# A change to a kernel

A Trainium2 kernel in Tile. Each change is traced through the code before it is run; then its result is given, and at the end why.

## The inputs

From the reference program:

~~~python
kernel_name = 'mk_conv_attn_hybrid_d4_conv_nchw128_5daa79'
~~~

The reference program's inputs, by name, type and shape:

~~~text
x: float32 [4, 128, 48, 48]
L0_conv_ln1_g: float32 [128]
L0_conv_ln1_b: float32 [128]
L0_conv_in_proj_w: float32 [512, 128]
L0_conv_conv_w: float32 [256, 1, 3, 3]
L0_conv_conv_b: float32 [256]
L0_conv_x_proj_w: float32 [4, 40, 256]
L0_conv_dt_w: float32 [4, 256, 8]
L0_conv_dt_b: float32 [4, 256]
L0_conv_A_logs: float32 [4, 256, 16]
L0_conv_Ds: float32 [4, 256]
L0_conv_outn_g: float32 [256]
L0_conv_outn_b: float32 [256]
L0_conv_out_proj_w: float32 [128, 256]
L1_conv_w_off: float32 [27, 128, 3, 3]
L1_conv_b_off: float32 [27]
L1_conv_weight: float32 [128, 128, 3, 3]
L1_conv_gamma: float32 [128]
L1_conv_beta: float32 [128]
L1_conv_run_mean: float32 [128]
L1_conv_run_var: float32 [128]
L2_attn_tok_W: float32 [128, 128]
L2_attn_tok_b: float32 [128]
L2_attn_ln1_g: float32 [8, 128]
L2_attn_ln1_b: float32 [8, 128]
L2_attn_Wq: float32 [8, 128, 128]
L2_attn_bq: float32 [8, 128]
L2_attn_Wk: float32 [8, 128, 128]
L2_attn_bk: float32 [8, 128]
L2_attn_Wv: float32 [8, 128, 128]
L2_attn_bv: float32 [8, 128]
L2_attn_Wo: float32 [8, 128, 128]
L2_attn_bo: float32 [8, 128]
L2_attn_ln2_g: float32 [8, 128]
L2_attn_ln2_b: float32 [8, 128]
L2_attn_W1: float32 [8, 128, 512]
L2_attn_b1: float32 [8, 512]
L2_attn_W2: float32 [8, 512, 128]
L2_attn_b2: float32 [8, 128]
L2_attn_proj: float32 [8, 44, 16]
L2_attn_enc_lin_W: float32 [128, 10]
L2_attn_enc_lin_b: float32 [10]
L2_attn_dec_lin_W: float32 [10, 128]
L2_attn_dec_lin_b: float32 [128]
L2_ffn_gate_w: float32 [64, 128]
L2_ffn_gate_b: float32 [64]
L2_ffn_weight1: float32 [64, 129, 512]
L2_ffn_weight2: float32 [64, 513, 128]
L3_attn_qkv_w: float32 [384, 128]
L3_attn_qkv_b: float32 [384]
L3_attn_out_w: float32 [128, 128]
L3_attn_out_b: float32 [128]
L3_ffn_gate_w: float32 [64, 128]
L3_ffn_gate_b: float32 [64]
L3_ffn_weight1: float32 [64, 129, 512]
L3_ffn_weight2: float32 [64, 513, 128]
~~~

## The kernel

This version passes the check below. Parts that the changes do not touch are left out, as marked.

~~~python
from contextlib import ExitStack
import numpy as np
import concourse.bass as bass
import concourse.tile as tile
from concourse import mybir
from concourse.masks import make_identity
F32 = mybir.dt.float32
I32 = mybir.dt.int32
AF = mybir.ActivationFunctionType
ALU = mybir.AluOpType
AX = mybir.AxisListType
PSUM = bass.MemoryType.PSUM
DRAM = bass.MemoryType.DRAM
P = 128
NB = 4
C = 128
HW = 48
L = HW * HW
NT = L // P
BLK = 384
NBLK = L // BLK
G3 = BLK // P
DI = 256
ND = DI // P
NS = 16
NR = 8
NK = 4
CH = 768
NCH = L // CH
TAPS = 9
TW = HW + 3
TROWS = TW * TW
NOFF = 3 * TAPS
NL = 8
NH2 = 8
DH2 = 16
# ... lines 37 to 42 stand in the diff
NE = 64
HID = 512
NHC = HID // P
TOPK = 8
EG = 4
# ... lines 48 to 55 left out
class Env:
    def __init__(self, ctx, tc):
        self.tc, self.nc = tc, tc.nc
        nc = self.nc
        self.const = ctx.enter_context(tc.tile_pool(name="const", bufs=1))
        self.ident = self.const.tile([P, P], F32, name="ident")
        make_identity(nc, self.ident)
# ... lines 63 to 69 left out
PIECES = [
# ... lines 71 to 75 left out
CT = 512
HBUF = 3
HB = BLK // 2
def _layer0(ctx, env, dr, io, table, offs):
    nc, tc, ident = env.nc, env.tc, env.ident
    cp = ctx.enter_context(tc.tile_pool(name="l0c", bufs=1))
    wp = ctx.enter_context(tc.tile_pool(name="l0w", bufs=1))
    sp = ctx.enter_context(tc.tile_pool(name="l0s", bufs=2))
    ps = ctx.enter_context(tc.tile_pool(name="l0p", bufs=2, space=PSUM))
    pf = ctx.enter_context(tc.tile_pool(name="l0f", bufs=1, space=PSUM))
    pu = ctx.enter_context(tc.tile_pool(name="l0u", bufs=1, space=PSUM))
    py = ctx.enter_context(tc.tile_pool(name="l0y", bufs=1, space=PSUM))
    def load(name, shape):
        t = cp.tile(shape, F32, name=name)
        nc.sync.dma_start(t, io[name])
        return t
    banks = []
    def psum(*shape):
        if banks:
            banks.append(banks.pop(0))
            pool, name = banks[-1]
            return pool.tile(list(shape), F32, name=name, tag=name)
        return pf.tile(list(shape), F32, name="pf", tag="pf")
# ... lines 99 to 116 left out
    nc.vector.reduce_sum(dsum, Ds, axis=AX.X)
# ... lines 118 to 135 left out
    b0 = py.tile([P, CT], F32, name="b0")
# ... lines 137 to 176 left out
    def before(im, j):
        cols = bass.ts(j, BLK)
        t = {}
        def fetch():
            t["xb"] = sp.tile([P, BLK], F32, name="xb")
# ... lines 182 to 185 left out
                nc.tensor.transpose(pt[:, g, :], t["xb"][:, bass.ts(g, P)], ident)
# ... lines 187 to 262 left out
    def prepare(x, before_it):
# ... lines 264 to 279 left out
        def projected(s):
            nc.scalar.copy(t["xd"][:, bass.ts(s, BLK)], t.pop("pp"))
            if s == CH // BLK - 1:
                x.rows = dr.tile([NS, CH], F32, name="rows", bufs=2)
                nc.sync.dma_start(x.rows, t["xd"][NR : NR + NS, :])
# ... lines 285 to 301 left out
        def parts(s, d):
# ... lines 303 to 306 left out
            bias = dtb[:, d, k : k + 1]
# ... lines 308 to 433 left out
        tt = ps.tile([P, 2, DI], F32, name="ps", tag="ps")
# ... lines 435 to 489 left out
        cols = bass.ts(j, BLK)
# ... lines 491 to 495 left out
                t["xb"] = sp.tile([P, CH], F32, name="rB", bufs=3)[:, :BLK]
# ... lines 497 to 499 left out
                t["xb"] = sp.tile([P, BLK], F32, name="xb")
# ... lines 501 to 559 left out
            nc.vector.tensor_add(t["xb"], t["xb"], t.pop("po"))
            nc.gpsimd.tensor_copy(rows_of(pads[0], j), by_row(t["xb"]))
# ... lines 562 to 564 left out
                nc.tensor.transpose(pt[:, g, :], t["xb"][:, bass.ts(g, P)], ident)
# ... lines 566 to 599 left out
    def offsets(im, j):
        t = {}
        def own(*shape):
# ... lines 603 to 607 left out
        def rows(i):
# ... lines 609 to 626 left out
            nc.vector.tensor_copy(ft, t.pop("pt"))
# ... lines 628 to 650 left out
    pieces = [Piece(images[b], *p) for b in range(NB) for p in PIECES]
    def step_of(g):
        return (pieces[g // NS], g % NS) if 0 <= g < len(pieces) * NS else None
    def do(part, g, *rest):
        if step_of(g):
            part(*step_of(g), *rest)
# ... lines 657 to 664 left out
    with tc.manual_schedule(engines=ORDERED):
# ... lines 666 to 685 left out
        for g in range(len(pieces) * NS + 2):
# ... lines 687 to 690 left out
            if (p, n) == (0, 5) and b < NB:
# ... lines 692 to 695 left out
                cols = [lambda d=d, j=j: columns(d, j) for j in range(NCH) for d in range(ND)]
# ... lines 697 to 740 left out
def _positions_of(ctx, env, io, offs, index, corners):
    nc, tc = env.nc, env.tc
    cp = ctx.enter_context(tc.tile_pool(name="l1c", bufs=1))
    sp = ctx.enter_context(tc.tile_pool(name="l1s", bufs=2))
    grid = cp.tile([P, 2, NT, TAPS], F32, name="grid")
    nc.sync.dma_start(grid, io["l1_grid"])
    for b in range(NB):
# ... lines 748 to 775 left out
        wq = sp.tile([P, NT, TAPS, 4], F32, name="wq")
# ... lines 777 to 783 left out
def normed_T(env, sp, ps, src, mean, rstd, i0, out, scale=1.0, bias=None):
    nc = env.nc
    xn = sp.tile([P, G3, C], F32, name="xn", tag="xn")
    for g in range(G3):
        i = i0 + g
        nc.vector.tensor_scalar(
            xn[:, g, :],
            src[:, i, :],
            mean[:, i : i + 1],
            rstd[:, i : i + 1],
            op0=ALU.subtract,
            op1=ALU.mult,
        )
    pt = ps.tile([P, BLK], F32, name="pt", tag="ps")
    for g in range(G3):
        nc.tensor.transpose(pt[:, bass.ts(g, P)], xn[:, g, :], env.ident)
    if bias is None:
        nc.scalar.copy(out, pt)
    else:
        nc.scalar.activation(out, pt, AF.Identity, bias=bias, scale=scale)
# ... lines 804 to 806 left out
NBL = NB * NBLK
LAG = 9
FLAG = LAG + 3
AHEAD = 3
WAHEAD = 4
HOLES = 17
NG = 6
# ... lines 814 to 820 stand in the diff
    cp = ctx.enter_context(tc.tile_pool(name="l2c", bufs=1))
    wp = ctx.enter_context(tc.tile_pool(name="l2w", bufs=2))
# ... lines 823 to 829 stand in the diff
        nc.sync.dma_start(t, io[name])
        return t
    def psum(*shape):
        return ps.tile(list(shape), F32, name="psum", tag="ps")
    cols = load("l2_cols", [P, NL, NCOL])
# ... lines 835 to 842 stand in the diff
    dec_b = cp.tile([P, 1, C], F32, name="dec_b")
    nc.sync.dma_start(dec_b[:, 0, :], io["l2_dec_b"].to_broadcast([P, C]))
    tok_w = load("l2_tok_w", [P, C])
    tok_b = bp.tile([P, 1, C], F32, name="v")
    nc.sync.dma_start(tok_b[:, 0, :], io["l2_tok_b"].to_broadcast([P, C]))
    full = cp.tile([P, P], F32, name="full")
# ... lines 849 to 861 stand in the diff
        mv = sp.tile([P, NT, nc.vector.BN_AGGR_DIM], F32, name="mv", bufs=20)
        rstd = sp.tile([P, NT], F32, name="rstd", bufs=20)
        return mv, rstd
    def measure(st, b, j, i0=None):
        i0 = j * G3 if i0 is None else i0
# ... lines 867 to 871 left out
    def finish(st, t0, t1):
        mv, rstd = st
        r = rstd[:, t0:t1]
        nc.vector.tensor_scalar_add(r, mv[:, t0:t1, 1], 1e-5)
        nc.gpsimd.tensor_tensor(r, r, env.half[:, : t1 - t0], ALU.pow)
    def normed(st, b, j, engine, name, i0=None):
# ... lines 878 to 880 left out
        if engine is nc.scalar:
            own = slice(i0, i0 + G3)
            shift = sp.tile([P, G3], F32, name="shift")
            nc.vector.scalar_tensor_tensor(
                shift, mv[:, own, 0], -1.0, rstd[:, own], op0=ALU.mult, op1=ALU.mult
            )
            for g in range(G3):
                nc.scalar.activation(
                    xn[:, g, :],
                    h[:, b * NT + j * G3 + g, :],
                    AF.Identity,
                    bias=shift[:, g : g + 1],
                    scale=rstd[:, i0 + g : i0 + g + 1],
                )
            return xn
        for g in range(G3):
            i = j * G3 + g
            engine.tensor_scalar(
# ... lines 899 to 903 left out
                op1=ALU.mult,
            )
        return xn
    def transposed(xn, pt):
        for g in range(G3):
            nc.tensor.transpose(pt[:, bass.ts(g, P)], xn[:, g, :], ident)
    w_parts = [
        wp.tile([P, DFF], F32, name="w1"),
# ... lines 912 to 918 stand in the diff
    conv_w += [w_parts[1][:, t, :] for t in range(4)] + [w_parts[2]]
    for t in range(TAPS):
# ... lines 921 to 928 stand in the diff
    nc.scalar.sqrt(var, var)
    nc.vector.reciprocal(var, var)
    nc.vector.tensor_mul(scale, scale, var)
    nc.vector.tensor_mul(mean, mean, scale)
    nc.vector.tensor_sub(shift, shift, mean)
    for t in range(TAPS):
        nc.vector.tensor_mul(conv_w[t], conv_w[t], scale)
    pe = bp.tile([P, NT, C], F32, name="dk")
    nc.scalar.dma_start(pe, io["l2_pe"])
    nc.gpsimd.tensor_add(pe, pe, tok_b.to_broadcast([P, NT, C]))
# ... lines 939 to 941 left out
    class Sampled:
        def __init__(self, n):
            self.n = n
            self.b, self.j = divmod(n, NBLK)
            own = slice(n * G3, (n + 1) * G3)
            self.idx = sp.tile([P, G3 * TAPS], I32, name="idx")
            nc.sync.dma_start(self.idx, index[:, own, :].rearrange("p t k -> p (t k)"))
            self.wq = sp.tile([P, G3 * TAPS, 4], F32, name="wq4")
            nc.sync.dma_start(self.wq, corners[:, own, :, :].rearrange("p t k q -> p (t k) q"))
# ... lines 951 to 953 left out
        def gather(self, k):
            own = (self.n * G3 * TAPS + k) % (NG + NGT) - NG
            if own >= 0 and self.n * G3 * TAPS + k < NGTAPS:
                own = (NB - 1) * NT + own * 4
# ... lines 958 to 1024 left out
    def convolve(n):
# ... lines 1026 to 1031 left out
        steps = []
        for i in range(G3):
            steps += [lambda k=k: turn(k) for k in range(i * TAPS, (i + 1) * TAPS, 3)]
            steps.append(lambda i=i: sampled[n].out(i))
        return steps + [lambda: sampled.pop(n).done()]
    def embed(n):
        if not 0 <= n < NBL:
            return []
        b, j = divmod(n, NBLK)
        t = {}
        def norm():
            t["xn"] = normed(st0.pop(n), b, j, nc.scalar, "fn", 0)
        def turn():
            pt = psum(P, BLK)
            transposed(t["xn"], pt)
            t["xT"] = sp.tile([P, BLK], F32, name="uT", bufs=1)
            nc.scalar.copy(t["xT"], pt)
            t["pe"] = sp.tile([P, G3, C], F32, name="wqsq", bufs=1)
            nc.sync.dma_start(t["pe"], pos[:, j * G3 : (j + 1) * G3, :])
        def project():
            pp = psum(P, G3, C)
            for g in range(G3):
                nc.tensor.matmul(
                    pp[:, g, :], t["xT"][:, bass.ts(g, P)], tok_w, start=True, stop=True
                )
            nc.vector.tensor_add(h[:, at(b, j), :], pp, t["pe"])
            measure(st1[b], b, j)
            finish(st1[b], j * G3, (j + 1) * G3)
        return [norm, turn, project]
    def weights(i):
        def weight(name, shape):
# ... lines 1063 to 1069 stand in the diff
        w["rows"] = weight("rows", [1, 2, C])
        w["col"] = lambda c: cols[:, i, c : c + 1]
# ... lines 1072 to 1081 stand in the diff
        nc.tensor.matmul(pb, w["col"](BV), w["wo"], start=True, stop=True)
        nc.vector.tensor_add(rows[:, 0, :], rows[:, 0, :], pb)
        pb = psum(P, 2, C)
        nc.tensor.matmul(pb, ones, rows.rearrange("p r c -> p (r c)"), start=True, stop=True)
        w["bias"] = wp.tile([P, 2, C], F32, name="bias")
        nc.scalar.copy(w["bias"], pb)
    gathering = list(range(NBL))
    def spare():
        return nc.vector if gathering else nc.gpsimd
# ... lines 1091 to 1109 stand in the diff
            self.latent = i + 1 == NL // 2
            self.first = first
            self.second = [stats() for b in range(NB)]
            self.after = [stats() for b in range(NB)]
            self.image = [{} for b in range(NB)]
            self.block = {}
    def block(y, n):
        b, j = divmod(n, NBLK)
        return y.block.setdefault(n, {}), y.image[b], b, j
    def k0(y, n):
        t, s, b, j = block(y, n)
        engine = nc.scalar if gathering else nc.gpsimd
        t["xn"] = normed(y.first[b], b, j, engine, "kn")
        t["early"] = not gathering
        if not gathering:
            biased(y.w, 0, b, j)
    def k1(y, n):
        t, s, b, j = block(y, n)
        col = y.w["col"]
# ... lines 1129 to 1138 stand in the diff
        t["xT"] = sp.tile([P, BLK], F32, name="xT", bufs=LAG)
        nc.scalar.activation(
            t["xT"],
            pt,
            AF.Identity,
            bias=col(LN1B),
            scale=col(LN1G),
            accum_out=s["xs"][:, j : j + 1],
# ... lines 1147 to 1154 stand in the diff
        dk, v = s["dk"][2 * j // NBLK], s["v"][2 * j // NBLK]
        pv = psum(P, G3, C + NH2)
        for g in range(G3):
            a = bass.ts(g, P)
            nc.tensor.matmul(pv[:, g, :C], t["xT"][:, a], y.w["wv"], start=True, stop=True)
        for g in range(G3):
            a = bass.ts(g, P)
            nc.tensor.matmul(pv[:, g, C:], t["ksq"][:, a], sq_sum, start=True, stop=True)
# ... lines 1163 to 1257 stand in the diff
    def q3(y, n):
        t, s, b, j = block(y, n)
# ... lines 1260 to 1270 stand in the diff
        rd = sp.tile([P, G3 * NH2, 1], F32, name="rd")
        pnv = pn.rearrange("p g (h d) -> p (g h) d", d=VW)
        nc.vector.reciprocal(rd, pnv[:, :, DH2:])
        t["o"] = sp.tile([P, G3, C], F32, name="o", bufs=1)
        nc.vector.tensor_mul(
            t["o"].rearrange("p g (h d) -> p (g h) d", d=DH2),
            pnv[:, :, :DH2],
            rd.to_broadcast([P, G3 * NH2, DH2]),
        )
    def q4(y, n):
        t, s, b, j = block(y, n)
# ... lines 1282 to 1284 left out
        nc.scalar.copy(t["oT"], po)
    def q5(y, n):
        t, s, b, j = block(y, n)
        pp = psum(P, G3, C)
        for g in range(G3):
            nc.tensor.matmul(
                pp[:, g, :], t["oT"][:, bass.ts(g, P)], y.w["wo"], start=True, stop=True
# ... lines 1292 to 1294 left out
    def q6(y, n):
        t, s, b, j = block(y, n)
# ... lines 1297 to 1301 left out
    def f1(y, n):
        t, s, b, j = block(y, n)
        col = y.w["col"]
        pt = psum(P, BLK)
# ... lines 1306 to 1308 left out
    def f2(y, n):
# ... lines 1310 to 1313 left out
            nc.tensor.matmul(pg, y.w["w1"][:, bass.ts(f, P)], t["uT"], start=True, stop=True)
            nc.scalar.activation(t["gl"][:, f, :], pg, AF.Gelu, bias=y.w["col"](B1 + f))
    def f3(y, n):
# ... lines 1317 to 1338 left out
        pt = psum(P, BLK)
# ... lines 1340 to 1342 left out
    def m1(y, n):
        if not y.latent:
            return
        t, s, b, j = block(y, n)
# ... lines 1347 to 1349 left out
        nc.scalar.activation(t["z"], pz, AF.Gelu, bias=enc_b)
    def m2(y, n):
        if not y.latent:
            return
        t, s, b, j = block(y, n)
# ... lines 1355 to 1357 left out
        nc.vector.tensor_add(h[:, at(b, j), :], pp, dec_b.to_broadcast([P, G3, C]))
        measure(y.after[b], b, j)
    def m3(y, n):
        if not y.latent:
            return
        t, s, b, j = block(y, n)
# ... lines 1364 to 1366 left out
    def do(step, slot):
        if 0 <= slot < NL * NBL:
            i, n = divmod(slot, NBL)
            step(layers[i], n)
    pieces = []
    def whole(y, n):
        if n % NBLK == NBLK - 1:
# ... lines 1374 to 1380 stand in the diff
                pieces.pop(0)()
    with tc.manual_schedule(engines=ORDERED):
        fetch(0)
        for slot in range(-AHEAD, NL * NBL + FLAG + 3):
            i, n = divmod(slot, NBL)
            if 0 <= i < NL - 1 and n == max(FLAG + 4, NBL - AHEAD + 1):
                layers[i + 1] = Layer(i + 1, layers[i].after)
            if 0 <= i < NL - 1 and n == NBL - 2:
# ... lines 1389 to 1394 stand in the diff
                gathering.clear()
            total = len(early)
            passed = 0
            def one():
                nonlocal passed
                passed += 1
                while early and (total - len(early)) * HOLES < total * passed:
                    early.pop(0)()
                if gathering:
# ... lines 1404 to 1431 stand in the diff
            do(k3, slot)
            do(whole, slot)
            one()
            one()
            do(f0, slot - FLAG + 1)
            do(q5, slot - LAG - 1)
            some(1)
            one()
            do(q2, slot - LAG)
            some(1)
            one()
            do(m2, slot - FLAG - 2)
            do(q6, slot - LAG - 1)
            do(f4, slot - FLAG - 1)
            do(m3, slot - FLAG - 2)
# ... lines 1447 to 1453 stand in the diff
            nc.vector.tensor_add(T[:, at(b, j), :], t, th)
def experts(env, io, pre, T, out=None):
    with ExitStack() as ctx:
        _experts(ctx, env, io, pre, T, out)
def _experts(ctx, env, io, pre, T, final):
    nc, tc, ident = env.nc, env.tc, env.ident
    cp = ctx.enter_context(tc.tile_pool(name=pre + "c", bufs=1))
    wp = ctx.enter_context(tc.tile_pool(name=pre + "w", bufs=4))
    sp = ctx.enter_context(tc.tile_pool(name=pre + "s", bufs=2))
    ps = ctx.enter_context(tc.tile_pool(name=pre + "p", bufs=8, space=PSUM))
    w1_io, w2_io = io[pre + "w1"], io[pre + "w2"]
    npair = NB // 2
    def psum(*shape):
        return ps.tile(list(shape), F32, name="psum", tag="ps")
    gate_w = cp.tile([P, NE], F32, name="gate_w")
    nc.sync.dma_start(gate_w, io[pre + "gate_w"])
    gate_b = cp.tile([P, 1], F32, name="gate_b")
    for r in range(2):
        nc.sync.dma_start(gate_b[r * NE : (r + 1) * NE, :], io[pre + "gate_b"])
    b1 = cp.tile([NE, HID], F32, name="b1")
    nc.scalar.dma_start(b1, w1_io[:, C, :])
    b2 = cp.tile([NE, C], F32, name="b2")
    nc.scalar.dma_start(b2, w2_io[:, HID, :])
    xh = cp.tile([P, NB * NT, C], F32, name="xh")
    G = cp.tile([P, npair, L], F32, name="G")
    pooled = cp.tile([P, NE, QC], F32, name="pooled")
    nc.gpsimd.memset(pooled, 0.0)
    oT = cp.tile([P, NB, NE], F32, name="oT")
    image = [{} for b in range(NB)]
    def measure(b):
        t = image[b]
        def tiles(i0):
# ... lines 1486 to 1493 left out
            if i0 + G3 == NT:
                mean, rstd = t["mv"][:, :, 0], t["rstd"]
# ... lines 1496 to 1501 left out
    def gates(q):
        t = {}
        def norm(j):
            for r in range(2):
                b = 2 * q + r
                m = image[b]
                for g in range(G3):
                    i = j * G3 + g
                    src, dst = T[:, b * NT + i, :], xh[:, b * NT + i, :]
                    scale = m["rstd"][:, i : i + 1]
# ... lines 1512 to 1523 left out
        def turn(j):
            t[j] = []
            for r in range(2):
# ... lines 1527 to 1530 left out
                xT = sp.tile([P, BLK], F32, name=f"xT{r}")
# ... lines 1532 to 1551 left out
    def select(q):
        p = G[:, q, :]
        t = {}
        def largest():
            t["top"] = sp.tile([P, TOPK], F32, name="top")
            nc.vector.max(out=t["top"], in_=p)
            t["mx"] = sp.tile([P, 1], F32, name="mx")
            nc.vector.tensor_scalar_mul(t["mx"], t["top"][:, :1], -1.0)
# ... lines 1560 to 1596 left out
    class Group:
        def __init__(self, e0):
            self.e0 = e0
            self.w1 = wp.tile([P, EG, HID], F32, name="w1")
            nc.sync.dma_start(self.w1, w1_io[e0 : e0 + EG, :C, :].rearrange("e d f -> d e f"))
            self.w2 = wp.tile([P, EG, NHC, C], F32, name="w2")
# ... lines 1603 to 1605 left out
        def own(self, g):
# ... lines 1607 to 1654 left out
        pt = psum(P, BLK)
# ... lines 1656 to 1727 left out
KW = 512
UNIT_LAG = 3
def _layer3(ctx, env, io, T):
    nc, tc, ident = env.nc, env.tc, env.ident
    cp = ctx.enter_context(tc.tile_pool(name="l3c", bufs=1))
    bp = ctx.enter_context(tc.tile_pool(name="l3b", bufs=2))
    sp = ctx.enter_context(tc.tile_pool(name="l3s", bufs=2))
    ps = ctx.enter_context(tc.tile_pool(name="l3p", bufs=1, space=PSUM))
    pa = ctx.enter_context(tc.tile_pool(name="l3a", bufs=1, space=PSUM))
    pb = ctx.enter_context(tc.tile_pool(name="l3x", bufs=1, space=PSUM))
    po = ctx.enter_context(tc.tile_pool(name="l3o", bufs=1, space=PSUM))
    def load(name, shape):
        t = cp.tile(shape, F32, name=name)
        nc.sync.dma_start(t, io[name])
        return t
    def psum(*shape):
        return ps.tile(list(shape), F32, name="ps", tag="ps")
# ... lines 1745 to 1750 left out
    bias = cp.tile([P, 1, C], F32, name="bias")
# ... lines 1752 to 1761 left out
        def some(g0):
            if g0 == 0:
                t["st"] = sp.tile([P, NT, nc.vector.BN_STATS_DIM], F32, name="st")
                im.mv = sp.tile([P, NT, nc.vector.BN_AGGR_DIM], F32, name="mv")
                im.rstd = sp.tile([P, NT], F32, name="rstd")
                im.q = bp.tile([P, NP3, L], F32, name="q")
                im.k = bp.tile([P, NP3, L], F32, name="k")
            for g in range(g0, g0 + G3):
                nc.vector.bn_stats(out=t["st"][:, g, :], in_=im.T[:, g, :])
                nc.vector.bn_aggr(out=im.mv[:, g, :], in_=t["st"][:, g, :])
            if g0 + G3 == NT:
                nc.vector.tensor_scalar_add(im.rstd, im.mv[:, :, 1], 1e-5)
                nc.gpsimd.tensor_tensor(im.rstd, im.rstd, env.half[:, :NT], ALU.pow)
        return [lambda g0=g0: some(g0) for g0 in range(0, NT, G3)]
    def prepare(im, j):
# ... lines 1777 to 1790 left out
        def turn():
            own = im.T[:, j * G3 : (j + 1) * G3, :]
# ... lines 1793 to 1796 left out
            t["xT"] = sp.tile([P, BLK], F32, name="xT")
            nc.scalar.copy(t["xT"], pt)
        def project(s, p):
            pq = psum(P, BLK)
            nc.tensor.matmul(pq, w_qk[:, s, p, :], t["xT"], start=True, stop=True)
# ... lines 1802 to 1827 left out
    def largest(im, j):
        t = {}
        def part(i, s):
            n = (i + 1) * P
            at, end = s * KW, min(s * KW + KW, n)
            if s == 0:
                t["mx"] = sp.tile([P, 2, NP3, -(-L // KW)], F32, name="mx")
            sc = pa.tile([P, 2, NP3, KW], F32, name="sc")
            for p in range(NP3):
                for r in range(2):
                    r0 = r * 64 + p * DH3
                    rows = slice(r0, r0 + DH3)
# ... lines 1840 to 1846 left out
            if end == n:
                own = sc[:, :, :, n - P - at : n - at]
# ... lines 1849 to 1851 left out
            if end == n:
                top = sp.tile([P, 2, NP3], F32, name="top")
                nc.vector.reduce_max(top, t["mx"][:, :, :, : s + 1], axis=AX.X)
                for p in range(NP3):
                    neg = spread[p][:, i - j * G3, (1 - p) * DH3 :: 2 * DH3]
# ... lines 1857 to 1881 left out
    def scores(x, t):
        g0 = max(t - x.j * G3, 0)
        cols = slice(g0 * P, BLK)
        sc = pb.tile([P, 2, 512], F32, name="scT")
        for r in range(2):
            rows = slice(r * 64, r * 64 + 64)
# ... lines 1888 to 1896 left out
        if t >= x.j * G3:
            own = pT[:, :, g0 * P : (g0 + 1) * P]
# ... lines 1899 to 1908 left out
    def weighed(x, t):
        g0 = max(t - x.j * G3, 0)
        cols = slice(g0 * P, BLK)
# ... lines 1912 to 1960 left out
    with tc.manual_schedule(engines=ORDERED):
# ... lines 1962 to 1971 left out
        waiting, done, doing = [], [], []
        for i, x in enumerate(blocks):
# ... lines 1974 to 1985 left out
            for t in range(n):
# ... lines 1987 to 1994 left out
                waiting.append((x, t))
                if len(waiting) > UNIT_LAG:
                    y, s = waiting.pop(0)
# ... lines 1998 to 2012 left out
def program(tc, io, out):
    with ExitStack() as ctx:
        env = Env(ctx, tc)
        nc = tc.nc
        dr = ctx.enter_context(tc.tile_pool(name="dr", bufs=1, space=DRAM))
# ... lines 2018 to 2023 left out
        state = ctx.enter_context(tc.tile_pool(name="state", bufs=1))
        T = state.tile([P, NB * NT, C], F32, name="T")
# ... lines 2026 to 2029 left out
def positions(dim):
    inv = np.float32(1.0) / np.float32(10000.0) ** (
        np.arange(0, dim, 2, dtype=np.float32) / np.float32(dim)
    )
    s = np.arange(L, dtype=np.float32)[:, None] * inv[None, :].astype(np.float32)
    return np.sin(s), np.cos(s)
def constants():
    n, c = np.arange(L), np.arange(C)
    tap = np.arange(TAPS)
    grid = np.stack(
        [n[:, None] // HW + tap // 3 - 1, n[:, None] % HW + tap % 3 - 1]
# ... lines 2041 to 2050 stand in the diff
        "l2_sin": np.tile(np.repeat(sin, 2, axis=1), (1, NH2)).T * sign[:, None],
        "l2_cos": np.tile(np.repeat(cos, 2, axis=1), (1, NH2)).T,
        "l2_pe": np.concatenate(positions(C), axis=1).reshape(NT, P, C).transpose(1, 0, 2),
# ... lines 2054 to 2076 stand in the diff
        proj[:, h * DH2 : (h + 1) * DH2, h * NF : (h + 1) * NF] = l2["proj"].transpose(0, 2, 1)
    w_qk = np.zeros((C, 2, NP3, 2, 2, DH3), np.float32)
    wide = l3["qkv_w"][: 2 * C].T.reshape(C, 2, NP3, 2, DH3)
    for p in range(NP3):
        w_qk[:, :, p, :, p] = wide[:, :, p]
    w_qk = w_qk.reshape(C, 2, NP3, P)
    b_qk = np.zeros((2, NP3, 2, 2, DH3), np.float32)
    for p in range(NP3):
        b_qk[:, p, :, p] = l3["qkv_b"][: 2 * C].reshape(2, NP3, 2, DH3)[:, p]
        b_qk[1, p, :, 1 - p, 0] = 1.0
    b_qk = b_qk.reshape(2, NP3, P).transpose(2, 0, 1)
    o = {
        "x": i["x"].reshape(NB, C, L),
        "l0_ln_g": l0["ln1_g"][:, None],
        "l0_ln_b": l0["ln1_b"][:, None],
        "l0_ipT": l0["in_proj_w"].T,
        "l0_cw": l0["conv_w"].reshape(ND, P, TAPS).transpose(1, 0, 2),
# ... lines 2094 to 2097 left out
        "l0_Al": l0["A_logs"].reshape(NK, ND, P, NS).transpose(2, 1, 0, 3),
# ... lines 2099 to 2101 left out
        "l0_opT": l0["out_proj_w"].T.reshape(ND, P, C).transpose(1, 0, 2),
        "l1_woT": l1["w_off"].reshape(NOFF, C, TAPS)[perm].transpose(1, 2, 0),
        "l1_bo": l1["b_off"][perm][:, None],
        "l1_w": l1["weight"].reshape(C, C, TAPS).transpose(1, 2, 0),
# ... lines 2106 to 2109 left out
        "l2_cols": np.stack(cols, -1).transpose(1, 0, 2),
        "l2_rows": np.stack([l2["bo"], l2["b2"]], 1)[:, None],
        "l2_proj": proj,
        "l2_tok_w": l2["tok_W"],
        "l2_tok_b": l2["tok_b"][None],
        "l2_enc_w": l2["enc_lin_W"],
        "l2_enc_b": l2["enc_lin_b"][:, None],
        "l2_dec_w": l2["dec_lin_W"],
        "l2_dec_b": l2["dec_lin_b"][None],
        "l2_w1": l2["W1"],
        "l2_w2": l2["W2"].reshape(NL, DFF // P, P, C).transpose(0, 2, 1, 3),
        "l3_wqk": w_qk,
        "l3_bqk": b_qk,
        "l3_wv": l3["qkv_w"][2 * C :].T,
        "l3_v_b": l3["qkv_b"][2 * C :, None],
        "l3_owT": l3["out_w"].T,
        "l3_ob": l3["out_b"][None],
# ... lines 2127 to 2134 stand in the diff
        o[pre + "w1"] = i[name + "weight1"]
        o[pre + "w2"] = i[name + "weight2"]
    return o
def kernel(**inputs):
    from concourse import bacc
    from concourse.bass_utils import run_bass_kernel_spmd
    arrays = {**layout({k: np.asarray(v) for k, v in inputs.items()}), **constants()}
    arrays = {k: np.ascontiguousarray(v) for k, v in arrays.items()}
    nc = bacc.Bacc("TRN2", target_bir_lowering=False, num_devices=1)
    io = {
        k: nc.dram_tensor(k, v.shape, mybir.dt.from_np(v.dtype), kind="ExternalInput").ap()
# ... lines 2146 to 2151 left out
    return r.results[0]["out"].reshape(NB, C, HW, HW)
~~~

## The check

Each version is built for the chip and then run in the instruction-level simulator with its race detector on. The run must end, and the outputs must be finite and agree with the reference within bounds. A version can fail by a data race, a semaphore race, a deadlock, NaN or inf, wrong values, a read of memory that it has not written, or a refusal by the build. The simulator fills memory that was never written with NaN and refuses most reads of bytes that still belong to an earlier tile. Tile gives a tile its slot at its first write; tiles of one tag take their slots in the order in which the code first writes them, while other ready work may be reordered; a deadlock over slots is found when the kernel is built. The race detector takes semaphore waits and drains, with what follows from them, as order. Queue order serves between TensorE's matmuls and transposes, except in the row-tile case below; on another engine it does not order a compute instruction's write after an earlier compute instruction's read, whatever the distance. It also counts as data races, when nothing orders them, two engines on one PSUM bank and 32-partition quadrant, reads included; two matmuls from different row tiles of one tiling mode into one bank and quadrant; and two Pool instructions in which different Q7 cores both read or both write the same 16 partitions, the cores being counted from each operand's start partition. A wait on an engine's compute instruction covers its earlier compute instructions. Most reads of SBUF or PSUM bytes last written under another tensor's name are refused, padding included.

## Change 1, to the kernel above

~~~diff
--- before.py
+++ after.py
@@ -37,6 +37,9 @@
 NF = 44
 DFF = 512
 LAT = 10
+NRG = NH2 // 2
+PF = 2 * NF
+FW = 32
 FCH = -(-NH2 * NF // P)
 VW = DH2 + 1
 EPSF = 1e-4
@@ -814,7 +817,7 @@
 NGT = 4
 NGTAPS = 16 * G3 * TAPS
 EXP_LN = "natural_log_exp_and_others"
-LN1G, LN1B, BQ, BQS, BK, BKS, BV, LN2G, LN2B, B1 = range(10)
+LN1G, LN1B, BQ, BK, BV, LN2G, LN2B, B1 = range(8)
 NCOL = B1 + DFF // P
 def _layers12(ctx, env, io, table, index, corners, T):
     nc, tc, ident, ones = env.nc, env.tc, env.ident, env.ones_row
@@ -823,7 +826,8 @@
     bp = ctx.enter_context(tc.tile_pool(name="l2b", bufs=3))
     sp = ctx.enter_context(tc.tile_pool(name="l2s", bufs=2))
     dr = ctx.enter_context(tc.tile_pool(name="l2d", bufs=1, space=DRAM))
-    ps = ctx.enter_context(tc.tile_pool(name="l2p", bufs=7, space=PSUM))
+    ps = ctx.enter_context(tc.tile_pool(name="l2p", bufs=3, space=PSUM))
+    pfp = ctx.enter_context(tc.tile_pool(name="l2f", bufs=1, space=PSUM))
     pcp = ctx.enter_context(tc.tile_pool(name="l2pc", bufs=1, space=PSUM))
     def load(name, shape):
         t = cp.tile(shape, F32, name=name, bufs=1)
@@ -835,8 +839,7 @@
     cos = load("l2_cos", [P, L])
     sin = load("l2_sin", [P, L])
     sq_sum = load("l2_sqsum", [P, NH2])
-    own = load("l2_own", [P, FCH, NH2, VW])
-    eps_row = load("l2_eps", [1, NH2 * VW])
+    eps_col = load("l2_eps", [P, 2])
     enc_w = load("l2_enc_w", [P, LAT])
     enc_b = load("l2_enc_b", [LAT, 1])
     dec_w = load("l2_dec_w", [LAT, C])
@@ -849,13 +852,18 @@
     nc.vector.memset(full, EPSF)
     ones8 = cp.tile([NH2, P], F32, name="ones8")
     nc.vector.memset(ones8, 1.0)
-    e_bufs = [cp.tile([P, FCH * P], F32, name=f"e{n}") for n in range(G3)]
-    for e in e_bufs:
-        nc.gpsimd.memset(e[:, NF * NH2 :], 0.0)
+    RW = G3 * PF
+    e_all = cp.tile([P, (G3 - 1) * NF + FCH * G3 * P], F32, name="e")
+    nc.gpsimd.memset(e_all, 0.0)
+    e_own = bass.AP(
+        e_all.tensor,
+        e_all.offset,
+        [e_all.ap[0], (RW, NRG), (NF, 2 * G3), (G3, NF)],
+    )
+    wide = cp.tile([P, 2, FCH * P], F32, name="wide")
+    nc.gpsimd.memset(wide, 0.0)
     h = T
     kept = dr.tile([P, NB * NT, C], F32, name="kept")
-    def chunk(c):
-        return slice(c * P, min((c + 1) * P, NF * NH2))
     def at(b, j):
         return slice(b * NT + j * G3, b * NT + (j + 1) * G3)
     def stats():
@@ -912,7 +920,7 @@
         wp.tile([P, DFF // P, C], F32, name="w2"),
         wp.tile([P, C], F32, name="wo"),
     ]
-    for n in ("wq", "wk", "wqr", "wkr", "wv", "proj", "rows"):
+    for n in ("wq", "wk", "wv", "proj", "rows"):
         shape = {"proj": [P, NH2 * NF], "rows": [1, 2, C]}.get(n, [P, C])
         nc.gpsimd.memset(wp.tile(shape, F32, name=n), 0.0)
     conv_w = [w_parts[0][:, bass.ts(t, C)] for t in range(4)]
@@ -921,8 +929,8 @@
         nc.sync.dma_start(conv_w[t], io["l1_w"][:, t, :])
     shift = cp.tile([P, C], F32, name="shift1")
     nc.scalar.dma_start(shift, io["l1_beta"].to_broadcast([P, C]))
-    wide = bp.tile([P, 3, C], F32, name="v")
-    scale, mean, var = (wide[:, i, :] for i in range(3))
+    stat = bp.tile([P, 3, C], F32, name="v")
+    scale, mean, var = (stat[:, i, :] for i in range(3))
     for t, n in ((scale, "gamma"), (mean, "mean"), (var, "var")):
         nc.scalar.dma_start(t, io["l1_" + n].to_broadcast([P, C]))
     nc.vector.tensor_scalar_add(var, var, 1e-5)
@@ -1063,7 +1071,7 @@
             t = wp.tile(shape, F32, name=name)
             nc.sync.dma_start(t, io["l2_" + name][i])
             return t
-        w = {n: weight(n, [P, C]) for n in ("wq", "wk", "wqr", "wkr", "wv", "wo")}
+        w = {n: weight(n, [P, C]) for n in ("wq", "wk", "wv", "wo")}
         w["w1"] = weight("w1", [P, DFF])
         w["w2"] = weight("w2", [P, DFF // P, C])
         w["proj"] = weight("proj", [P, NH2 * NF])
@@ -1072,10 +1080,10 @@
         return w
     def prepare(w):
         nc.gpsimd.tensor_scalar_mul(w["proj"], w["proj"], DH2**-0.25)
-        w["wv17"] = wp.tile([P, NH2, VW], F32, name="wv17")
-        nc.gpsimd.memset(w["wv17"], 0.0)
+        w["wvp"] = wp.tile([P, 2, NRG, FW], F32, name="wvp")
+        nc.gpsimd.memset(w["wvp"], 0.0)
         nc.gpsimd.tensor_copy(
-            w["wv17"][:, :, :DH2], w["wv"].rearrange("p (h d) -> p h d", d=DH2)
+            w["wvp"][:, :, :, :DH2], w["wv"].rearrange("p (r s d) -> p s r d", s=2, d=DH2)
         )
         rows = w["rows"]
         pb = psum(1, C)
@@ -1091,19 +1099,37 @@
     def biased(w, r, b, j):
         hb = h[:, at(b, j), :]
         spare().tensor_add(hb, hb, w["bias"][:, r : r + 1, :].to_broadcast([P, G3, C]))
-    def rotated(w, name, b0, b1, xT, j):
+    def projected(w, name, bias, xT):
+        pa = psum(P, BLK)
+        nc.tensor.matmul(pa, w[name], xT, start=True, stop=True)
+        q = sp.tile([P, BLK], F32, name=name, bufs=1)
+        r = sp.tile([P, BLK], F32, name=name + "r", bufs=1)
+        sq = sp.tile([P, BLK], F32, name=name + "sq", bufs=1)
+        nc.scalar.activation(q, pa, AF.Identity, bias=bias)
+        nc.scalar.activation(sq, q, AF.Square)
+        for i in range(2):
+            nc.sync.dma_start(r[i::2, :], q[1 - i :: 2, :])
+        return q, r, sq
+    def rotated(q, r, j):
         a = bass.ts(j, BLK)
-        pa, pb = psum(P, BLK), psum(P, BLK)
-        nc.tensor.matmul(pa, w[name], xT, start=True, stop=True)
-        nc.tensor.matmul(pb, w[name + "r"], xT, start=True, stop=True)
-        q = sp.tile([P, BLK], F32, name=name, bufs=1)
-        r = sp.tile([P, BLK], F32, name="r")
-        sq = sp.tile([P, BLK], F32, name=name + "sq", bufs=1)
-        nc.vector.scalar_tensor_tensor(q, pa, b0, cos[:, a], op0=ALU.add, op1=ALU.mult)
-        nc.scalar.activation(sq, pa, AF.Square, bias=b0)
-        nc.vector.scalar_tensor_tensor(r, pb, b1, sin[:, a], op0=ALU.add, op1=ALU.mult)
+        nc.vector.tensor_mul(r, r, sin[:, a])
+        nc.vector.tensor_mul(q, q, cos[:, a])
         spare().tensor_add(q, q, r)
-        return q, sq
+    def features(w, q):
+        pd = pfp.tile([P, NRG, 512], F32, name="pd")
+        for g in range(G3):
+            for r in range(NRG):
+                rows = slice(r * FW, (r + 1) * FW)
+                nc.tensor.matmul(
+                    pd[:, r, :RW].rearrange("p (h g m) -> p h g m", h=2, m=NF)[:, :, g, :],
+                    q[rows, bass.ts(g, P)],
+                    w["proj"][rows, r * PF : (r + 1) * PF],
+                    start=True,
+                    stop=True,
+                )
+        return pd
+    def by_head(pd):
+        return pd[:, :, :RW].rearrange("p r (c m) -> p r c m", m=NF)
     class Layer:
         def __init__(self, i, first):
             self.w = weights(i)
@@ -1129,10 +1155,10 @@
         if not t.pop("early"):
             biased(y.w, 0, b, j)
         if j % (NBLK // 2) == 0:
-            s.setdefault("dk", []).append(bp.tile([P, NT // 2, NH2 * NF], F32, name="dk"))
+            s.setdefault("dk", []).append(bp.tile([P, NH2, NT // 2, NF], F32, name="dk"))
             s.setdefault("v", []).append(bp.tile([P, NT // 2, NH2, VW], F32, name="v"))
         if j == 0:
-            s["kmax"] = sp.tile([P, NT, NH2], F32, name="kmax")
+            s["kmax"] = sp.tile([P, NBLK, G3 * NH2], F32, name="kmax")
             s["xs"] = sp.tile([P, NBLK], F32, name="xs")
         pt = psum(P, BLK)
         transposed(t["xn"], pt)
@@ -1147,8 +1173,10 @@
         )
     def k2(y, n):
         t, s, b, j = block(y, n)
-        col = y.w["col"]
-        t["k"], t["ksq"] = rotated(y.w, "wk", col(BK), col(BKS), t["xT"], j)
+        t["k"], t["kr"], t["ksq"] = projected(y.w, "wk", y.w["col"](BK), t["xT"])
+    def kr(y, n):
+        t, s, b, j = block(y, n)
+        rotated(t["k"], t["kr"], j)
     def k3(y, n):
         t, s, b, j = block(y, n)
         t0 = j * G3 % (NT // 2)
@@ -1163,95 +1191,134 @@
         vt = v[:, t0 : t0 + G3]
         nc.scalar.activation(vt[:, :, :, DH2], pv[:, :, C:], AF.Exp, scale=-1.0)
         for g in range(G3):
-            i = j * G3 + g
-            pd = psum(P, NH2 * NF)
-            nc.tensor.matmul(pd, t["k"][:, bass.ts(g, P)], y.w["proj"], start=True, stop=True)
-            nc.scalar.copy(dk[:, t0 + g, :], pd)
-            nc.vector.reduce_max(
-                s["kmax"][:, i, :], pd.rearrange("p (h m) -> p h m", m=NF), axis=AX.X
-            )
-        for g in range(G3):
             nc.vector.tensor_mul(
                 vt[:, g, :, :DH2],
                 pv[:, g, :C].rearrange("p (h d) -> p h d", d=DH2),
                 vt[:, g, :, DH2:].to_broadcast([P, NH2, DH2]),
             )
+        pd = features(y.w, t["k"])
+        nc.scalar.copy(
+            dk[:, :, t0 : t0 + G3, :].rearrange("p (r h) t m -> p r h (t m)", h=2),
+            pd[:, :, :RW].rearrange("p r (h c) -> p r h c", h=2),
+        )
+        nc.vector.reduce_max(
+            s["kmax"][:, j, :].rearrange("p (r c) -> p r c", r=NRG), by_head(pd), axis=AX.X
+        )
     def largest_keys(s):
         km = sp.tile([P, NH2], F32, name="km")
         top = sp.tile([NH2, 1], F32, name="top")
-        wide = sp.tile([NH2, NH2], F32, name="wide")
+        neg = sp.tile([NH2, NH2], F32, name="neg")
         s["kall"] = sp.tile([P, NH2], F32, name="kall")
         def tokens():
-            nc.vector.reduce_max(km, s["kmax"].rearrange("p t h -> p h t"), axis=AX.X)
+            k24 = sp.tile([P, G3 * NH2], F32, name="k24")
+            nc.vector.reduce_max(k24, s["kmax"].rearrange("p j c -> p c j"), axis=AX.X)
+            nc.vector.reduce_max(
+                km, k24.rearrange("p (h g) -> p h g", g=G3), axis=AX.X
+            )
             xs = sp.tile([P, 1], F32, name="xs1")
             nc.vector.reduce_sum(xs, s["xs"], axis=AX.X)
-            s["xb"] = sp.tile([P, P], F32, name="xb", bufs=1)
-            nc.vector.tensor_scalar_mul(s["xb"], full, xs)
-            s["pc"] = pcp.tile([P, FCH, NH2 * VW], F32, name="pc")
+            s["xe"] = sp.tile([P, 1], F32, name="xe")
+            nc.vector.tensor_scalar_mul(s["xe"], xs, EPSF)
+            s["pc"] = pcp.tile([P, 2, NF], F32, name="pc")
             s["kv"] = sp.tile([P, FCH, NH2 * VW], F32, name="kv")
         def partitions():
             pt = psum(NH2, P)
             nc.tensor.transpose(pt, km, ident)
             nc.vector.reduce_max(top, pt, axis=AX.X)
             nc.vector.tensor_scalar(
-                wide, ident[:NH2, :NH2], top, -1.0, op0=ALU.mult, op1=ALU.mult
+                neg, ident[:NH2, :NH2], top, -1.0, op0=ALU.mult, op1=ALU.mult
             )
         def spread():
             pt = psum(P, NH2)
-            nc.tensor.matmul(pt, ones8, wide, start=True, stop=True)
+            nc.tensor.matmul(pt, ones8, neg, start=True, stop=True)
             nc.vector.tensor_copy(s["kall"], pt)
         tokens()
         wait = lambda: None
         return [wait, wait, partitions, spread]
     def key_exp(s, hd):
         for dk in s["dk"]:
-            d = dk[:, :, hd * NF : (hd + 1) * NF]
+            d = dk[:, hd, :, :]
             nc.scalar.activation(d, d, AF.Exp, bias=s["kall"][:, hd : hd + 1])
-    def context(y, s, c):
-        n = chunk(c).stop - chunk(c).start
-        out = s["pc"][:n, c, :]
-        nc.tensor.matmul(
-            out, s["xb"][:, :n], y.w["wv17"].rearrange("p h d -> p (h d)"), start=True, stop=False
+    def context(s, t0, t1):
+        for t in range(t0, t1):
+            dk, v = (s[n][2 * t // NT] for n in ("dk", "v"))
+            own = t % (NT // 2)
+            for i in range(2):
+                for r in range(NRG):
+                    h = 2 * r + i
+                    nc.tensor.matmul(
+                        s["pc"][r * FW : r * FW + VW, i, :],
+                        v[:, own, h, :],
+                        dk[:, h, own, :],
+                        start=t == 0 and i == 0,
+                        stop=t == NT - 1 and i == 1,
+                    )
+    def all_tokens(y, s):
+        pt = psum(P, 2)
+        for i in range(2):
+            nc.tensor.matmul(
+                pt[:, i : i + 1],
+                y.w["wvp"][:, i].rearrange("p r d -> p (r d)"),
+                s["xe"],
+                start=True,
+                stop=True,
+            )
+        s["add"] = sp.tile([P, 2, 1], F32, name="add")
+        nc.vector.tensor_add(s["add"][:, :, 0], pt, eps_col)
+    def spread_heads(s):
+        for r in range(NRG):
+            rows = slice(r * FW, r * FW + VW)
+            for i in range(2):
+                nc.vector.tensor_tensor(
+                    wide[rows, i, (2 * r + i) * NF : (2 * r + i + 1) * NF],
+                    s["pc"][rows, i, :],
+                    s["add"][rows, i].to_broadcast([VW, NF]),
+                    ALU.add,
+                )
+    def by_feature(s, c):
+        pt = psum(P, 2, NRG, FW)
+        for i in range(2):
+            nc.tensor.transpose(
+                pt[:, i].rearrange("p r d -> p (r d)"), wide[:, i, bass.ts(c, P)], ident
+            )
+        nc.vector.tensor_copy(
+            s["kv"][:, c, :].rearrange("p (r s d) -> p s r d", s=2, d=VW), pt[:, :, :, :VW]
         )
-        nc.tensor.matmul(out, ones[:, :n], eps_row, start=False, stop=False)
-        for t in range(NT):
-            nc.tensor.matmul(
-                out,
-                s["dk"][2 * t // NT][:, t % (NT // 2), chunk(c)],
-                s["v"][2 * t // NT][:, t % (NT // 2)].rearrange("p h d -> p (h d)"),
-                start=False,
-                stop=t == NT - 1,
-            )
-        nc.vector.tensor_mul(s["kv"][:n, c, :], out, own[:n, c].rearrange("p h d -> p (h d)"))
     def q0(y, n):
         t, s, b, j = block(y, n)
-        col = y.w["col"]
-        t["q"], t["qsq"] = rotated(y.w, "wq", col(BQ), col(BQS), t.pop("xT"), j)
+        t["q"], t["qr"], t["qsq"] = projected(y.w, "wq", y.w["col"](BQ), t.pop("xT"))
+    def qr(y, n):
+        t, s, b, j = block(y, n)
+        rotated(t["q"], t["qr"], j)
     def q1(y, n):
         t, s, b, j = block(y, n)
+        pq = psum(P, G3, NH2)
         for g in range(G3):
-            pd = psum(P, NH2 * NF + NH2)
-            a = bass.ts(g, P)
-            nc.tensor.matmul(pd[:, NH2 * NF :], t["qsq"][:, a], sq_sum, start=True, stop=True)
-            nc.tensor.matmul(pd[:, : NH2 * NF], t["q"][:, a], y.w["proj"], start=True, stop=True)
-            dd = pd[:, : NH2 * NF].rearrange("p (h m) -> p h m", m=NF)
-            mx = sp.tile([P, NH2], F32, name="mx", bufs=4)
-            nc.vector.reduce_max(mx, dd, axis=AX.X)
-            nc.vector.tensor_add(mx, mx, pd[:, NH2 * NF :])
-            e = e_bufs[g][:, : NH2 * NF]
-            nc.vector.tensor_sub(
-                e.rearrange("p (h m) -> p h m", m=NF),
-                dd,
-                mx.unsqueeze(2).to_broadcast([P, NH2, NF]),
-            )
-            nc.scalar.activation(e, e, AF.Exp)
+            nc.tensor.matmul(
+                pq[:, g, :], t["qsq"][:, bass.ts(g, P)], sq_sum, start=True, stop=True
+            )
+        pd = features(y.w, t["q"])
+        mx = sp.tile([P, NRG, G3 * 2], F32, name="mx")
+        nc.vector.reduce_max(mx, by_head(pd), axis=AX.X)
+        mxh = mx.rearrange("p r (h g) -> p (r h) g", g=G3)
+        nc.vector.tensor_add(mxh, mxh, pq.rearrange("p g h -> p h g"))
+        nc.vector.tensor_sub(
+            e_own,
+            by_head(pd),
+            mx.unsqueeze(3).to_broadcast([P, NRG, G3 * 2, NF]),
+        )
+    def qe(y, n):
+        nc.scalar.activation(e_own, e_own, AF.Exp)
     def q2(y, n):
         t, s, b, j = block(y, n)
         t["eT"] = []
         for g in range(G3):
             pt = psum(P, FCH, P)
             for c in range(FCH):
-                nc.tensor.transpose(pt[:, c, :], e_bufs[g][:, bass.ts(c, P)], ident)
+                at0 = g * NF + c * G3 * P
+                nc.tensor.transpose(
+                    pt[:, c, :], e_all[:, at0 : at0 + G3 * P - G3 + 1 : G3], ident
+                )
             eT = sp.tile([P, FCH, P], F32, name="eT", bufs=G3)
             nc.scalar.activation(eT, pt, AF.Identity, bias=full[:, :1])
             t["eT"].append(eT)
@@ -1260,11 +1327,10 @@
         pn = psum(P, G3, NH2 * VW)
         for g in range(G3):
             for c in range(FCH):
-                r = chunk(c).stop - chunk(c).start
                 nc.tensor.matmul(
                     pn[:, g, :],
-                    t["eT"][g][:r, c, :],
-                    s["kv"][:r, c, :],
+                    t["eT"][g][:, c, :],
+                    s["kv"][:, c, :],
                     start=c == 0,
                     stop=c == FCH - 1,
                 )
@@ -1374,7 +1440,10 @@
             s = y.image[n // NBLK]
             pieces.extend(largest_keys(s))
             pieces.extend(lambda hd=hd: key_exp(s, hd) for hd in range(NH2))
-            pieces.extend(lambda c=c: context(y, s, c) for c in range(FCH))
+            pieces.extend(lambda t=t: context(s, t, t + 6) for t in range(0, NT, 6))
+            pieces.append(lambda: all_tokens(y, s))
+            pieces.append(lambda: spread_heads(s))
+            pieces.extend(lambda c=c: by_feature(s, c) for c in range(FCH))
     def some(count):
         for _ in range(count):
             if pieces:
@@ -1389,6 +1458,8 @@
                 prepare(layers[i + 1].w)
             early = convolve(slot + AHEAD)
             steps = embed(slot + AHEAD - 1)
+            if steps and not early:
+                early = [lambda: None] * (4 * G3 + 1)
             for place, step in zip((8, 10, 15), steps):
                 early.insert(place, step)
             if slot + AHEAD >= NBL and gathering:
@@ -1404,28 +1475,33 @@
                     weigh((slot + AHEAD) * G3 * TAPS + G3 * TAPS * passed // HOLES + WAHEAD)
             do(q0, slot - LAG)
             one()
+            do(k1, slot)
+            one()
+            do(q3, slot - LAG - 1)
+            some(1)
+            one()
+            one()
             do(f1, slot - FLAG)
             do(m0, slot - FLAG - 2)
             one()
-            do(k1, slot)
-            some(1)
-            one()
-            do(q3, slot - LAG - 1)
-            one()
-            do(f3, slot - FLAG - 1)
-            one()
-            one()
             do(k2, slot)
             one()
-            do(f2, slot - FLAG)
-            do(m1, slot - FLAG - 2)
+            do(qr, slot - LAG)
+            do(f3, slot - FLAG - 1)
             some(1)
             one()
             one()
             do(q1, slot - LAG)
-            do(k0, slot + 1)
             one()
             one()
+            do(kr, slot)
+            do(f2, slot - FLAG)
+            do(m1, slot - FLAG - 2)
+            do(qe, slot - LAG)
+            some(1)
+            one()
+            one()
+            do(k0, slot + 1)
             do(q4, slot - LAG - 1)
             some(1)
             one()
@@ -1447,7 +1523,7 @@
             one()
     for b in range(NB):
         for j in range(NBLK):
-            t = sp.tile([P, G3, C], F32, name="r")
+            t = sp.tile([P, G3, C], F32, name="wqr", bufs=1)
             nc.sync.dma_start(t, kept[:, at(b, j), :])
             th = sp.tile([P, G3, C], F32, name="eT", bufs=G3)
             nc.scalar.activation(th, h[:, at(b, j), :], AF.Tanh)
@@ -2041,10 +2117,7 @@
     ).astype(np.float32)
     sin, cos = positions(DH2)
     sign = np.where(c % 2, 1.0, -1.0).astype(np.float32)
-    own = np.zeros((FCH * P, NH2, VW), np.float32)
-    for h in range(NH2):
-        own[h * NF : (h + 1) * NF, h] = 1.0
-    eps = np.zeros((NH2, VW), np.float32)
+    eps = np.zeros((NRG, FW, 2), np.float32)
     eps[:, DH2] = L * EPSF
     return {
         "l1_grid": grid.reshape(2, NT, P, TAPS).transpose(2, 0, 1, 3),
@@ -2054,23 +2127,19 @@
         "l2_sqsum": np.where(c[:, None] // DH2 == np.arange(NH2), 0.5 * DH2**-0.5, 0.0).astype(
             np.float32
         ),
-        "l2_own": own.reshape(FCH, P, NH2, VW).transpose(1, 0, 2, 3),
-        "l2_eps": eps.reshape(1, NH2 * VW),
+        "l2_eps": eps.reshape(P, 2),
         "l3_later": np.where(c[:, None] < c, np.float32(NEG), np.float32(0.0)),
     }
 def layout(i):
     def chunks(a):
         a = a.reshape(a.shape[:-1] + (ND, P))
         return a.transpose((a.ndim - 1, a.ndim - 2) + tuple(range(a.ndim - 2)))
-    def swapped(a):
-        return a.reshape(a.shape[:-1] + (C // 2, 2))[..., ::-1].reshape(a.shape)
     l0 = {k[8:]: v for k, v in i.items() if k.startswith("L0_conv_")}
     l1 = {k[8:]: v for k, v in i.items() if k.startswith("L1_conv_")}
     l2 = {k[8:]: v for k, v in i.items() if k.startswith("L2_attn_")}
     l3 = {k[8:]: v for k, v in i.items() if k.startswith("L3_attn_")}
     perm = [*range(0, 2 * TAPS, 2), *range(1, 2 * TAPS, 2), *range(2 * TAPS, NOFF)]
-    cols = [l2["ln1_g"], l2["ln1_b"], l2["bq"], swapped(l2["bq"]), l2["bk"], swapped(l2["bk"])]
-    cols += [l2["bv"], l2["ln2_g"], l2["ln2_b"]]
+    cols = [l2["ln1_g"], l2["ln1_b"], l2["bq"], l2["bk"], l2["bv"], l2["ln2_g"], l2["ln2_b"]]
     cols += [l2["b1"][:, f : f + P] for f in range(0, DFF, P)]
     proj = np.zeros((NL, C, NH2 * NF), np.float32)
     for h in range(NH2):
@@ -2127,8 +2196,6 @@
     }
     for n in "qkvo":
         o["l2_w" + n] = l2["W" + n]
-    for n in "qk":
-        o["l2_w" + n + "r"] = swapped(l2["W" + n])
     for pre, name in (("f2_", "L2_ffn_"), ("f3_", "L3_ffn_")):
         o[pre + "gate_w"] = i[name + "gate_w"].T
         o[pre + "gate_b"] = i[name + "gate_b"][:, None]
~~~

### Trace

1. The hunks in the diff's order.
- Constants: `NRG`=4, `PF`=88, `FW`=32; the column names shrink, so `B1`=7 and `NCOL`=11.
- PSUM pools: `l2p` goes from 7 to 3 bufs, and a new `l2f` with one buf holds `pd`.
- Loads: `own` and `eps_row` go, and `eps_col` [128,2] comes.
- `e_bufs` become `e_all` with the hand-built view `e_own`; a zeroed `wide` [128,2,384] is added; `chunk` goes.
- The weight memset list loses `wqr` and `wkr`; the norm scratch is renamed `stat`.
- `prepare`: `wv17` becomes `wvp`.
- `rotated` splits into `projected` (with a DMA swap) and `rotated`; `features` and `by_head` are new.
- `dk` is [P,8,9,44] and `kmax` is [P,6,24]; k2, kr and k3 are rewritten.
- `largest_keys`, `context`, `all_tokens`, `spread_heads` and `by_feature` are new or changed.
- q0, qr, q1, qe, q2, q3, the pieces list, the `early` filler, the slot order, the tail tag `wqr` and the host constants change.

2. PSUM banks. `pd` is [P,4,512] F32, 8 KiB or 4 banks. `ps` takes 3. `pc` is 2·44·4=352 bytes, padded to 1 bank. The total is 8, which fits exactly.

3. Do the row tiles in `features` collide? Row group r reads `q[rows]` with K=32 from partition 32r and writes `pd[:, r, :RW]`, so bank r only ever sees row tile r. The Trainium skill (PSUM page) makes different row tiles in one bank the hazard; here each has its own. The three g trips go to columns h·132+g·44+m, disjoint, each with `start=True`. Clearing bits keeps data and nothing accumulates. The weights `w["proj"][rows, 88r:88r+88]` hold heads 2r and 2r+1, exactly the partitions 32r..32r+31. The output is [128,2,44] against a flat 88; `prepare` already writes a [P,2,C] tile from a flat operand.

4. k3 shapes. The `dk` slice has t stride 44, so (t m) merges to 132, giving [P,4,2,132]; the `pd` view is the same. The g order in `pd` matches t0+g. `reduce_max` gives [P,4,6] at r·6+h·3+g = 3·head+g. `tokens` reduces over j=0..5 into `k24`, then over g into `km`. All 24 columns of all six j are written before `whole` at j=5.

5. Is `context` a sound accumulation? At t=0, i=0, r=0..3 each `start` clears its own quadrant (outputs at partitions 0, 32, 64, 96, 17 high). Then i=1 with `start` false meets clear bits in columns 44..87 and overwrites. From t=1 both add. No later start occurs, because `start=t == 0 and i == 0`. Had r been the outer loop, quadrants would still be separate. The stop falls at t=17, i=1, in the same bank and quadrants; the skill's PSUM page gives stop no effect on the chip. These matmuls use all 128 rows, so they differ in column tiles only.

6. The epsilon term. `wvp[s,r,:16]` holds head 2r+s and zeros in 16..31 from the memset. `pt[32r+d, i]` is wv·(EPSF·xs). `eps` sets row 32r+16 to L·EPSF in both columns, which replaces the former row. `s["add"][rows, i]` is [17,1], broadcast to 44.

7. `wide`: rows 32r..32r+16, plane i, columns of head 2r+i are rewritten per image; everything else keeps the memset zeros. `by_feature` transposes 128 columns per c; `pt[f, i, r, d]` goes to `kv[f, head 2r+i, d]`. The head mask is therefore built into the zeros, and features 352..383 give zero rows. q3 now reads all 128 rows of c=2, which are written.

8. `e_own`: position = 264r+44c+3m with c=3h+g, equal to 44g+3f where f=44·head+m. Residues mod 3 for g=0,1,2 are 0,2,1, so no two elements meet. The highest written is 88+1053=1141. q2 reads from 44g+384c with step 3; the slice of span 382 gives 128 elements. At g=2, c=2 the last is 856+381=1237, below 1240. Padding f≥352 lies in its own residue class and stays zero from `nc.gpsimd.memset(e_all, 0.0)`. Padded eT is then EPSF times a zero kv row.

9. q1 operands. `mxh` is [P,8,3], as is `pq` rearranged. `tensor_sub` has one PSUM input and at most three free dims on each operand. That fits the 3-D patterns, and the partition comes from dim 0.

10. `projected`: the DMA fills even rows of r from odd rows of q and the reverse, 64 partitions each; both halves are written before `tensor_mul(r, r, sin)`. The q multiply follows the DMA read through Tile's dependency. The sin sign for even c is −1, as rotation needs. `sq` is Square of q after bias, before rotation overwrites q; it is unchanged in meaning.

11. Do the pieces finish in time? An image has 4+8+3+1+1+3=20. `some(1)` now runs 4 times before `whole` and 2 after, 6 a slot. Image 0: slot 5 takes 2, slots 6, 7, 8 take 18, so 20 are done in slot 8; q3 first needs `kv` in slot 10. The `dk` ring of 3: image 1's second half is first written in slot 9's k3, after image 0's context (pieces 13-15) ended in slot 8. Image 2's second half in slot 15 reuses image 1's first, finished in slot 13.

12. Shared one-buffer tags. `wqsq` is written by q0 and by embed's turn. Convolve gives 13 steps, 16 with the inserts; turn is index 10, run by the 11th `one()`, project by the 16th. q1 lies between the 8th and 9th, so qsq is read before. `uT`: f2 precedes the 11th `one()`. At slot 21 convolve is empty; the new filler of 13 keeps these places.

13. The `one()` calls number 18 while `HOLES` is 17. `early` is empty by 17. The 18th gives `weigh` 28+4 past the base, the same as the next slot's first, 27+1+4. The body of `weigh` is left out; that limit already crossed into the next block at call 17.

14. Three `ps` bufs: the printed users each write and drain a tile before the third following one. The Sampled and f3 bodies are left out. In order, waits point to earlier code.

15. SBUF: removed are own 1632, eps 544, e_bufs 4608, weights 2048, wv17 1088, r 3072 and xb 512. Added are e_all 4960, wide 3072, wvp 2048, wkr and wqr 3072. The net is slightly less; small tiles give a few hundred bytes back. The whole total cannot be formed.

16. Host side: 7 columns plus 4 equal `NCOL`=11; no remaining printed line names the removed load `own`, `wqr` weights or `BQS`.

17. Weighing: no printed line yields a fault. The riskiest access is the interleaved view `e_own` with its strided reads, closed by the residues and the full memset; next are the shared starts in `pc`, closed by `start=t == 0 and i == 0` with i outside r. The remaining doubt is in unseen psum holders under 3 bufs. The forecast is a pass.

Verdict before the run: it passes the check (chance of passing: 80 in 100).

### Result

The version passed the check. It also gave the right result on a Trainium2 chip.

## Why change 1 passed

A near version deadlocked:

~~~text
DeadlockException: Deadlock detected!
Tile wq_68861 (needed by I-68862, InstDMACopy from kernel.py::1072) is waiting for a slot of tag 'wq' (without tag= or offset=, a tile's tag is its name) of pool 'l2w' (bufs=2); all of that tag's slots are held by wq_52247, wq_63606.
Tile wk_68863 (needed by I-68864, InstDMACopy from kernel.py::1072) is waiting for a slot of tag 'wk' (without tag= or offset=, a tile's tag is its name) of pool 'l2w' (bufs=2); all of that tag's slots are held by wk_52249, wk_63608.
[cut]
~~~

From that version to this one:

~~~diff
--- before.py
+++ after.py
@@ -1459,4 +1459,6 @@
             early = convolve(slot + AHEAD)
             steps = embed(slot + AHEAD - 1)
+            if steps and not early:
+                early = [lambda: None] * (4 * G3 + 1)
             for place, step in zip((8, 10, 15), steps):
                 early.insert(place, step)
~~~

The easiest place to break is slot 21. There `convolve(24)` gives nothing while `embed(23)` still gives three steps. Embed's `turn` shares two one-buffer tags: `uT` with `f1` (the allocation in `f1` is left out of the print; `f2` reads `t["uT"]`), `wqsq` with `q0`.

Without the added lines `early` holds only three steps. The test `(total - len(early)) * HOLES < total * passed` then runs `turn` at the sixth `one()`, since 17 < 18. That lies after `do(f1, slot - FLAG)` and `do(q0, slot - LAG)`, but before `do(q1, slot - LAG)` and `do(f2, slot - FLAG)`, the last readers of those tiles. `turn` therefore asks for slots that only later code in the ordered schedule frees.

With `early = [lambda: None] * (4 * G3 + 1)` there are 13 + 3 = 16 entries. `turn` has index 10 and runs at the eleventh call, after both readers.

The message names `wq` and `wk` of pool `l2w`, weights for a later layer whose two slots are never freed. These are likely downstream victims; the printed part does not name `uT` or `wqsq`. The rule comes from the check's text (slots at first write, deadlock found when built) and the code. The two runs differ in these lines only.

The trace in hindsight. The forecast was right. Step 12 decided it: it placed `turn` at the 11th `one()`, `q1` between the 8th and 9th, and saw that the filler of 13 keeps this at slot 21. Recounted, all of that holds; `f2` lies between the 10th and 11th. It did not work out the unfilled case, where `turn` comes at the sixth call.

The recounts also agree for 8 banks, 20 pieces, 18 calls, position 1237 below 1240, and the SBUF items. Steps 13 and 14 rested partly on left-out bodies (`weigh`, Sampled, `f3`); the pass settles the doubt about 3 `ps` bufs in the build and the unformed SBUF total. The chip run also gave the right result.

To carry over. When steps are spread over the holes of an ordered schedule and share one-buffer tags with other stages, recompute each step's hole for the slots where the list becomes short, and check that it still falls after the last reader of each shared tile.
